# Bit patterns of the on-chip float32r round-trip test that scales the second-layer bias

A Trainium2 kernel in raw Bass, reviewed for correctness before it was run.

## The reference

~~~python
import numpy as np
import jax
import jax.numpy as jnp
def _softmax(x, axis=-1):
    return jax.nn.softmax(x, axis=axis)
def _gelu(x):
    return jax.nn.gelu(x, approximate=True)
def _silu(x):
    return jax.nn.silu(x)
def _sigmoid(x):
    return jax.nn.sigmoid(x)
def _layernorm(x, axis=-1, eps=1e-05):
    m = jnp.mean(x, axis=axis, keepdims=True)
    v = jnp.var(x, axis=axis, keepdims=True)
    return (x - m) / jnp.sqrt(v + eps)
def _scatter_add(tgt, idx, src, axis=0):
    return tgt.at[idx].add(src)
def _segment_sum(src, seg, n):
    return jax.ops.segment_sum(src, seg, n)
kernel_name = 'mk_gnn_preln_d1_gnn_r8_d8cb73'
def setup_inputs(seed: int=0):
    np.random.seed(seed)
    _w = jnp.asarray
    def _rec_inputs():
        import jax
        import jax.numpy as jnp
        _gk = jax.random.key(seed)
        x = -0.0001006 + 1 * jax.random.normal(jax.random.fold_in(_gk, 1), (12500, 48), jnp.float32)
        src = jax.random.randint(jax.random.fold_in(_gk, 2), (400000,), 0, 12500, jnp.int32)
        dst = jnp.minimum((12500 * jax.random.uniform(jax.random.fold_in(_gk, 3), (400000,)) ** 2.0).astype(jnp.int32), 99999)
        _o = jnp.argsort(dst, stable=True)
        src = src[_o]
        dst = dst[_o]
        edge_attr_32 = 0.000189758 + 1.00013 * jax.random.normal(jax.random.fold_in(_gk, 11), (400000, 32), jnp.float32)
        return (x, src, dst, edge_attr_32)
    x, src, dst, edge_attr_32 = _rec_inputs()
    def _L0_gnn_setup():
        import jax, jax.numpy as jnp
        import numpy as np
        N_NODES = 12500
        key = jax.random.key(seed)
        k1, k2, k3, k4, k5, k6 = jax.random.split(key, 6)
        node_dim, edge_dim, hidden = (48, 32, 128)
        E = 200000
        x = jax.random.normal(k1, (N_NODES, node_dim), dtype=jnp.float32)
        edge_index = jax.random.randint(k2, (2, E), 0, N_NODES, dtype=jnp.int64)
        edge_attr = jax.random.normal(k3, (E, edge_dim), dtype=jnp.float32)
        in_dim = 2 * node_dim + edge_dim
        s1 = 1.0 / np.sqrt(in_dim)
        s2 = 1.0 / np.sqrt(hidden)
        W1 = jax.random.uniform(k4, (in_dim, hidden), minval=-s1, maxval=s1, dtype=jnp.float32)
        b1 = jax.random.uniform(k5, (hidden,), minval=-s1, maxval=s1, dtype=jnp.float32)
        W2 = jax.random.uniform(k6, (hidden, node_dim), minval=-s2, maxval=s2, dtype=jnp.float32)
        b2 = jnp.zeros((node_dim,), dtype=jnp.float32)
        return {'x': x, 'edge_index': edge_index, 'edge_attr': edge_attr, 'W1': W1, 'b1': b1, 'W2': W2, 'b2': b2}
    _L0_gnn_all = _L0_gnn_setup()
    _L0_gnn_in = {k: v for k, v in _L0_gnn_all.items() if k in ('W1', 'b1', 'W2', 'b2')}
    del _L0_gnn_all
    return {'x': x, 'src': src, 'dst': dst, 'edge_attr_32': edge_attr_32, 'L0_gnn_W1': _L0_gnn_in['W1'], 'L0_gnn_b1': _L0_gnn_in['b1'], 'L0_gnn_W2': _L0_gnn_in['W2'], 'L0_gnn_b2': _L0_gnn_in['b2']}
def reference(x, src, dst, edge_attr_32, L0_gnn_W1, L0_gnn_b1, L0_gnn_W2, L0_gnn_b2):
    import jax
    import jax.numpy as jnp
    def _L0_gnn_ref(x, edge_index, edge_attr, W1, b1, W2, b2):
        import jax, jax.numpy as jnp
        import numpy as np
        N_NODES = 12500
        src, dst = (edge_index[0], edge_index[1])
        x_i = x[dst]
        x_j = x[src]
        tmp = jnp.concatenate([x_i, x_j, edge_attr], axis=1)
        h = jax.nn.relu(tmp @ W1 + b1)
        msg = h @ W2 + b2
        out = jax.ops.segment_sum(msg, dst, num_segments=N_NODES)
        return out
    edge_index = jnp.stack([src, dst])
    h = jnp.maximum(_layernorm(x, axis=-1), 0.0)
    x = x + _L0_gnn_ref(h, edge_index, edge_attr_32, L0_gnn_W1, L0_gnn_b1, L0_gnn_W2, L0_gnn_b2)
    return x
_drawn_inputs = setup_inputs
def setup_inputs(seed=0):
    import zlib
    import numpy as np
    out = dict(_drawn_inputs(seed))
    spreads = {'L0_gnn_b2': (0.0, 0.1)}
    factors = {}
    for name, (base, spread) in spreads.items():
        noise = np.random.default_rng([zlib.crc32(name.encode()), seed]).standard_normal(out[name].shape)
        drawn = base * np.exp(spread * noise) if base else spread * noise
        out[name] = jnp.asarray(drawn.astype(out[name].dtype))
    for name, factor in factors.items():
        out[name] = (out[name] * factor).astype(out[name].dtype)
    return out
~~~

## The kernel before

This version passed the check below.

Parts that the change does not touch are left out, as marked.

~~~python
from contextlib import ExitStack
import concourse.bass as bass
from concourse import mybir
F32 = mybir.dt.float32
I32 = mybir.dt.int32
F32R = mybir.dt.float32r
BF16 = mybir.dt.bfloat16
ALU = mybir.AluOpType
ACT = mybir.ActivationFunctionType
AX = mybir.AxisListType
ds = bass.ds
P = 128
BANK = 512
TILES = 4
SLOTS = 4
WIN = 48
EPS = 1e-5
PAD_NODE = 64
PERIOD = 8
BLOCKS = 10
PARTS = 10
RUN_COLS = 5
HT_SLOTS = 4
EARLY = 14
EARLY_A = 36
EARLY_B = 20
LEAD = 4
def gnn(nc, x_rows, x_main, x_last, x_t, src_t, src_p, dst_t, dst_n, edge_t, w1, b1, w2, b2, out_t):
# ... lines 29 to 66 left out
    a_table = nc.dram_tensor("a_table", [padded, hidden], F32).ap()
    b_table = nc.dram_tensor("b_table", [padded, hidden], F32).ap()
    dst_row = nc.dram_tensor("dst_row", [P, n_tiles], F32).ap()
    key_row = nc.dram_tensor("key_row", [P, p_cols], F32).ap()
    base_row = nc.dram_tensor("base_row", [1, groups], F32).ap()
    ctx = ExitStack()
    with ctx:
        def sb(name, shape, dt=F32):
            return ctx.enter_context(nc.sbuf_tensor(name, shape, dt))
        def sem(name):
            return ctx.enter_context(nc.semaphore(name))
# ... lines 78 to 168 left out
        ps = ctx.enter_context(nc.psum_tensor("ps", [P, 8, BANK], F32))
# ... lines 170 to 181 left out
        stores = ((0, 3), (3, 7))
        store_of = [k for k, (u0, u1) in enumerate(stores) for _ in range(u0, u1)]
        x_first, x_second, x_rest = sem("x_first"), sem("x_second"), sem("x_rest")
        x_tail, xt_in, pads_zero = sem("x_tail"), sem("xt_in"), sem("pads_zero")
# ... lines 186 to 252 left out
        def _(sp):
# ... lines 254 to 287 left out
            for c in range(chunks):
# ... lines 289 to 294 left out
                if c == 3:
# ... lines 296 to 298 left out
                    sp.dma_start(dst_row, dst_nat).then_inc(dst_row_stored, 16)
                for k, (u0, u1) in enumerate(stores):
                    sp.wait_ge(ab_ready, c * units + u1)
                    j0, j1 = c * chunk_tiles + 2 * u0, c * chunk_tiles + 2 * u1
# ... lines 303 to 398 left out
        def _(pool):
# ... lines 400 to 418 left out
            pool.wait_ge(early_in, 16)
            for q, (rows, first, count) in enumerate(early_parts):
                for t in range(count):
                    pool.indirect_dma_start(rows[:, t, :], None, x_rows, bass.IndirectOffsetOnAxis(
# ... lines 423 to 522 left out
                s, u = it * PERIOD + k, k % SLOTS
                act.wait_ge(z_added, s + 1)
                z = gath[:, u, :, :]
                nc.scalar.activation(z, z, ACT.Relu).then_inc(r_ready, 1)
            def pick(r, c, it):
                n, t, q = c + it, r // 2, r % 2
                act.wait_ge(p_run_done, n * runs + r + 1)
                act.wait_ge(p_mask_ready, n + 1)
                if q == 0 and (t >= 2 or c):
                    act.wait_ge(p_h_ready, n * TILES + t - 1)
                act.sem_inc(waited)
                for j in range(RUN_COLS):
                    m = nc.scalar.activation(
                        p_sel[:, t % 2, RUN_COLS * q + j, :], ps_run[:, r % 2, j * split:(j + 1) * split], ACT.Copy,
                        scale=p_mask[:, RUN_COLS * q + j, t:t + 1])
                m.then_inc(p_picked, 1)
            def keep_tail_h(place):
                act.wait_ge(p_dst_hot_t, place + 1)
                act.wait_ge(p_turned, place + 1)
                nc.scalar.copy(p_lhs[0:feat, :], ps_p[0:feat, :]).then_inc(p_lhs_ready, 1)
            def keep_early_hi(c, it):
                if c:
                    act.wait_ge(p_turned, place_e(c - 1, it) + 1)
                    act.wait_ge(early_lo, c + it)
                else:
                    act.wait_ge(early_ready, 2)
                nc.scalar.copy(early_pair[:, :, 0, :], early_h[:, ds(it * TILES + c * TILES, TILES), :]).then_inc(early_hi, 1)
            def rectify_tail(place, first=False):
                if not first:
                    act.wait_ge(p_folded, place)
                act.sem_inc(waited)
                nc.scalar.activation(p_b2_deg[e_row:e_row + WIN, :], b2_bc[e_row:e_row + WIN, :], ACT.Copy,
                                     scale=p_deg[e_row:e_row + WIN, :]).then_inc(p_b2_ready, 1)
                act.wait_ge(p_z_ready, place + 1)
                nc.scalar.activation(p_r, ps_p.rearrange("p (t h) -> p t h", t=TILES), ACT.Relu).then_inc(p_r_ready, 1)
            def cycle(c, it, first=False, final=False):
                for j in range(PERIOD):
                    k = LEAD + c * PERIOD + j
                    if k >= SLOTS:
                        take_idx(k, it)
                    if k >= 3:
                        weigh_b2(k - 3, it)
                        rectify(k - 3, it)
                    if j == 0 and not first:
                        pick(runs - 1, c - 1, it)
                    if j > 0 and not final:
                        pick(j - 1, c, it)
                    if j == 0 and 0 < c <= EARLY:
                        keep_tail_h(place_e(c - 1, it))
                    if j == 2 and 0 < c <= EARLY:
                        rectify_tail(place_e(c - 1, it), c == 1)
                    if j == 4 and not first:
                        keep_tail_h(place_p(c - 1, it))
                    if j == 5 and c < EARLY:
                        keep_early_hi(c, it)
                    if j == 6 and not first:
                        rectify_tail(place_p(c - 1, it))
            act.wait_ge(early_var, len(early_parts))
            nc.scalar.activation(early_stat[:, 3, :], early_stat[:, 2, :], ACT.Sqrt).then_inc(early_std, 1)
            weigh_b2(0, 0)
            rectify(0, 0)
            act.wait_ge(early_ready, 2)
            for k in range(pieces):
                load_x(k)
            cycle(0, 0, first=True)
            cycle(1, 0)
            with act.Fori(0, EARLY - 2) as it:
                cycle(2, it)
            cycle(EARLY, 0)
            cycle(EARLY + 1, 0)
            with act.Fori(0, cycles - 3 - EARLY) as it:
                cycle(EARLY + 2, it)
            cycle(cycles - 1, 0, final=True)
            for k in range(fetched, fetched + 3):
                weigh_b2(k - 3, 0)
                rectify(k - 3, 0)
            act.wait_ge(flag_ready, 1)
            outside = act.value_load(flag[0:1, 0:1], min_val=0, max_val=n_edges)
            with act.If(outside > 0):
                with act.Fori(0, true_tiles) as t:
                    act.wait_ge(g_step, 6 * t + 6)
                    nc.scalar.activation(gen_z, gen_z, ACT.Relu).then_inc(g_r, 1)
                    act.wait_ge(g_turned, t + 1)
                    nc.scalar.copy(gen_zt, ps[:, 1, 0:P]).then_inc(g_rt, 1)
            with act.Else():
                act.nop()
        @block.vector
        def _(dve):
            def stats(c, between=None, aside=None):
                xc = x_sb[:, c * chunk_tiles:(c + 1) * chunk_tiles, :]
                nc.vector.tensor_reduce(stat[:, 0, :], xc, AX.X, ALU.add).then_inc(stat_step, 1)
                if between is not None:
                    split_lo(between)
                dve.wait_ge(stat_step, 4 * c + 1)
                nc.vector.scalar_tensor_tensor(
                    xc, stat[:, 0, :].unsqueeze(2).to_broadcast([P, chunk_tiles, feat]), -1.0 / feat, xc,
                    ALU.mult, ALU.add).then_inc(stat_step, 1)
                dve.wait_ge(stat_step, 4 * c + 2)
                nc.vector.tensor_tensor(sq_sb[:], xc, xc, ALU.mult).then_inc(stat_step, 1)
                dve.wait_ge(stat_step, 4 * c + 3)
                nc.vector.tensor_reduce(stat[:, 1, :], sq_sb[:], AX.X, ALU.add).then_inc(stat_step, 1)
                dve.wait_ge(stat_step, 4 * c + 4)
                nc.vector.tensor_scalar(stat[:, 2, :], stat[:, 1, :], 1.0 / feat, EPS, ALU.mult, ALU.add
                                        ).then_inc(var_ready, 1)
                if aside is not None:
                    aside()
                dve.wait_ge(std_ready, c + 1)
                if c:
                    dve.wait_ge(h_ready, c)
                nc.vector.reciprocal(stat[:, 4, :], stat[:, 3, :]).then_inc(rstd_ready, 1)
            def write_h(c):
                dve.wait_ge(rstd_ready, c + 1)
                nc.vector.scalar_tensor_tensor(
                    h_tmp[:, c % 2, :, :], x_sb[:, c * chunk_tiles:(c + 1) * chunk_tiles, :], 0.0,
                    stat[:, 4, :].unsqueeze(2).to_broadcast([P, chunk_tiles, feat]),
                    ALU.max, ALU.mult).then_inc(h_ready, 1)
            def split_lo(c):
                part = slice(c * chunk_tiles, (c + 1) * chunk_tiles)
                dve.wait_ge(hi_ready, c + 1)
                nc.vector.tensor_tensor(h_parts[:, part, feat:2 * feat], h_tmp[:, c % 2, :, :],
                                        h_parts[:, part, 0:feat].bitcast(F32), ALU.subtract).then_inc(lo_ready, 1)
            def early_stats(q):
                xc, first, count = early_parts[q]
                part = slice(first, first + count)
                sq = sq_sb[:, 0:count, :]
                dve.wait_ge(early_rows[q], 16 * count)
                nc.vector.tensor_reduce(early_stat[:, 0, part], xc, AX.X, ALU.add).then_inc(early_step, 1)
                dve.wait_ge(early_step, 4 * q + 1)
                nc.vector.scalar_tensor_tensor(
                    xc, early_stat[:, 0, part].unsqueeze(2).to_broadcast([P, count, feat]), -1.0 / feat, xc,
                    ALU.mult, ALU.add).then_inc(early_step, 1)
                dve.wait_ge(early_step, 4 * q + 2)
                nc.vector.tensor_tensor(sq, xc, xc, ALU.mult).then_inc(early_step, 1)
                dve.wait_ge(early_step, 4 * q + 3)
                nc.vector.tensor_reduce(early_stat[:, 1, part], sq, AX.X, ALU.add).then_inc(early_step, 1)
                dve.wait_ge(early_step, 4 * q + 4)
                nc.vector.tensor_scalar(early_stat[:, 2, part], early_stat[:, 1, part], 1.0 / feat, EPS, ALU.mult, ALU.add
                                        ).then_inc(early_var, 1)
            nc.vector.memset(w_raw[:], 0.0).then_inc(pads_zero, 1)
            dve.wait_ge(ident_ready, 1)
            nc.vector.tensor_copy(ident_r[:], ident[:]).then_inc(pads_zero, 1)
            nc.vector.memset(h_t[2 * feat:h_rows, :, :].bitcast(F32), 1.0).then_inc(pads_zero, 1)
            nc.vector.memset(b2_deg[:], 0.0).then_inc(pair_zero, 1)
            nc.vector.memset(pair_ident[:], 0.0).then_inc(pair_zero, 1)
            dve.wait_ge(pair_zero, 2)
            nc.vector.tensor_copy(pair_ident[0:WIN, 0:WIN], ident[0:WIN, 0:WIN]).then_inc(pair_ready, 1)
            nc.vector.tensor_copy(pair_ident[e_row:e_row + WIN, WIN:2 * WIN],
                                  ident[e_row:e_row + WIN, e_row:e_row + WIN]).then_inc(pair_ready, 1)
            dve.wait_ge(x_first, 16)
            stats(0)
            write_h(0)
            dve.wait_ge(w_hi_ready, 1)
            nc.vector.tensor_tensor(w_ab[:, 1, :, :], w_raw[:], w_ab[:, 0, :, :].bitcast(F32), ALU.subtract
                                    ).then_inc(w_lo_ready, 1)
            dve.wait_ge(x_second, 16)
            stats(1, 0)
            write_h(1)
            dve.wait_ge(x_rest, 16)
            dve.wait_ge(x_tail, 16)
            def find_bases():
                dve.wait_ge(dst_in, 16)
                firsts = dst_sb[0:1, :].rearrange("p (g t) -> p g t", t=TILES)[:, :, 0]
                nc.vector.tensor_scalar(base_f[:], firsts, float(n_nodes - WIN), None, ALU.min).then_inc(base_ready, 1)
                nc.vector.tensor_scalar(base_i[:], firsts, float(n_nodes - WIN), None, ALU.min).then_inc(base_ready, 1)
            def float_dst():
                dve.wait_ge(dst_nat_in, 16)
                nc.vector.tensor_copy(dst_nat, dst_nat.bitcast(I32)).then_inc(dst_float, 1)
            def split_keys():
                dve.wait_ge(src_in, 32)
                src_f, part_f, key_f = key_sb[:, 0, :].bitcast(I32), key_sb[:, 1, :], key_sb[:, 2, :]
                nc.vector.tensor_scalar(part_f, src_f, float(span), None, ALU.is_ge).then_inc(key_step, 1)
                for j in range(2, PARTS):
                    dve.wait_ge(key_step, j - 1)
                    nc.vector.scalar_tensor_tensor(part_f, src_f, float(j * span), part_f, ALU.is_ge, ALU.add
                                                   ).then_inc(key_step, 1)
                dve.wait_ge(key_step, PARTS - 1)
                nc.vector.scalar_tensor_tensor(key_f, part_f, -float(span), src_f, ALU.mult, ALU.add).then_inc(key_step, 1)
            def find_rel():
                dve.wait_ge(base_spread, 16)
                dve.wait_ge(iota_ready, 5)
                nc.vector.tensor_scalar(first_node[:], base_bc[0:WIN, :], iota_part[0:WIN, :], None, ALU.add
                                        ).then_inc(first_ready, 1)
                dve.wait_ge(dst_row_stored, 16)
                nc.vector.tensor_tensor(
                    dst_rel[:].rearrange("p (g t) -> p g t", t=TILES), dst_sb[:].rearrange("p (g t) -> p g t", t=TILES),
                    base_bc.unsqueeze(2).to_broadcast([P, groups, TILES]), ALU.subtract).then_inc(rel_ready, 1)
            asides = {2: find_bases, 3: float_dst, 4: split_keys, 5: lambda: early_stats(0)}
            for c in range(2, chunks):
                stats(c, c - 1, asides.get(c))
                write_h(c)
            split_lo(chunks - 1)
            dve.wait_ge(lo_ready, chunks)
            dve.wait_ge(hi_ready, chunks)
            dve.wait_ge(iota_ready, 5)
            number = h_tmp[:].rearrange("p b j f -> p (b j f)")[:, 9 * feat:9 * feat + 64].bitcast(I32)
            start = h_tmp[:].rearrange("p b j f -> p (b j f)")[:, 8 * feat + 1:8 * feat + 2]
            nc.vector.tensor_scalar(start, iota_part[:], 97.0, None, ALU.mult).then_inc(words_made, 1)
            dve.wait_ge(words_made, 1)
            nc.vector.tensor_scalar(number, iota_gen[:, 0:64], start, None, ALU.add).then_inc(words_made, 1)
            dve.wait_ge(words_made, 2)
            for q, (shift, sign) in enumerate(((12, 0x20000000), (15, -0x60000000), (12, 0x40000000))):
                nc.vector.tensor_scalar(words_i[:, 64 * q:64 * q + 64], number, shift, sign, ALU.logical_shift_left,
                                        ALU.bitwise_or).then_inc(words_made, 1)
            dve.wait_ge(words_turned, 1)
            dve.wait_ge(words_made, 5)
            nc.vector.tensor_tensor(same, ps[:, 6, 0:4 * feat], words, ALU.is_equal).then_inc(words_equal, 1)
            dve.wait_ge(words_equal, 1)
            nc.vector.tensor_reduce(same_all, same, AX.X, ALU.min).then_inc(words_equal, 1)
            dve.wait_ge(words_equal, 2)
            dve.wait_ge(w2_in, 32)
            nc.vector.tensor_scalar(b2_bc[:], b2_bc[:], same_all, None, ALU.mult).then_inc(words_equal, 1)
            nc.vector.memset(h_tab[:, node_tiles:BLOCKS * PARTS, :].bitcast(F32), 0.0).then_inc(wide_zero, 1)
            find_rel()
            early_stats(1)
            early_stats(2)
            early_stats(3)
            dve.wait_ge(rel_ready, 1)
            nc.vector.tensor_scalar(inside, dst_rel[:], 0.0, None, ALU.is_ge).then_inc(inside_step, 1)
            dve.wait_ge(inside_step, 1)
            nc.vector.scalar_tensor_tensor(inside, dst_rel[:], float(WIN), inside, ALU.is_lt, ALU.mult,
                                           accum_out=covered[:]).then_inc(inside_step, 1)
            early_stats(4)
            nc.vector.tensor_reduce(late_min[:, 0:1], base_f[:, groups - late_groups:groups], AX.X, ALU.min
                                    ).then_inc(settled_step, 1)
            dve.wait_ge(settled_step, 1)
            nc.vector.tensor_scalar(late_min[:, 1:2], late_min[:, 0:1], float(front), None, ALU.is_ge
                                    ).then_inc(settled_step, 1)
            dve.wait_ge(early_std, 1)
            nc.vector.reciprocal(early_stat[:, 4, :], early_stat[:, 3, :]).then_inc(early_rstd, 1)
            dve.wait_ge(early_rstd, 1)
            dve.wait_ge(inside_step, 2)
            for rows, first, count in ((early_b, EARLY_A, EARLY_B), (early_a, 0, EARLY_A)):
                part = slice(first, first + count)
                nc.vector.scalar_tensor_tensor(early_h[:, part, :], rows, 0.0,
                                               early_stat[:, 4, part].unsqueeze(2).to_broadcast([P, count, feat]),
                                               ALU.max, ALU.mult).then_inc(early_ready, 1)
            dve.wait_ge(cov_summed, 1)
            nc.vector.tensor_scalar(flag[:], ps_cov, -1.0, float(n_edges), ALU.mult, ALU.add
                                    ).then_inc(flag_ready, 1)
            dve.wait_ge(settled_step, 2)
            dve.wait_ge(flag_ready, 1)
            nc.vector.scalar_tensor_tensor(settled[:], flag[:], 0.0, late_min[:, 1:2], ALU.is_equal, ALU.mult
                                           ).then_inc(settled_ready, 1)
            dve.wait_ge(iota_copied, 2)
            dve.wait_ge(first_ready, 1)
            dve.wait_ge(ones_ready, 4)
            def make_hot(k, it):
                s, g, u = it * PERIOD + k, group_of(k, it), k % SLOTS
                if k >= SLOTS:
                    dve.wait_ge(summed, s - SLOTS + 1)
                nc.vector.tensor_tensor(
                    onehot[:, u, :, :], iota_ps.unsqueeze(1).to_broadcast([P, TILES, WIN]),
                    dst_rel[:, ds(g * TILES, TILES)].unsqueeze(2).to_broadcast([P, TILES, WIN]),
                    ALU.is_equal).then_inc(hot_ready, 1)
            def make_hot_t(k, it):
                s, g, u = it * PERIOD + k, group_of(k, it), k % SLOTS
                dve.wait_ge(dst_loaded[u], 16 * fills(k, it))
                dve.wait_ge(loaded[u], 32 * fills(k, it))
                if k >= SLOTS:
                    dve.wait_ge(z_ready, s - SLOTS + 1)
                    dve.wait_ge(b2_ready, s - SLOTS + 1)
                nc.vector.tensor_scalar(lhs[0:WIN, u, :], dst_bc[:, u, :], first_node[:, ds(g, 1)], None,
                                        ALU.is_equal, ALU.add, accum_out=deg[:, u:u + 1]).then_inc(hott_ready, 1)
            def add_z(k, it):
                s, u = it * PERIOD + k, k % SLOTS
                dve.wait_ge(z_ready, s + 1)
                dve.wait_ge(gathered[u], 16 * TILES * fills(k, it))
                z = gath[:, u, :, :].rearrange("p t h -> p (t h)")
                nc.vector.tensor_tensor(z, ps_z[:, k % 2, :], z, ALU.add).then_inc(z_added, 1)
            def copy_sums(k, it):
                dve.wait_ge(summed, it * PERIOD + k + 1)
                nc.vector.tensor_copy(sums[:], ps_sum).then_inc(sums_copied, 1)
            def add_out(k, it, after_p=None, beside_p=None):
                bases = [dve.value_load(base_i[0:1, ds(group_of(k - 1 + h, it), 1)], min_val=0, max_val=n_nodes - WIN)
                         for h in range(2)]
                dve.wait_ge(folded, it * (PERIOD // 2) + k // 2 + 1)
                if beside_p is not None:
                    dve.wait_ge(p_folded, beside_p + 1)
                if after_p is not None:
                    dve.wait_ge(p_out_added, after_p + 1)
                for h in range(2):
                    if k > 1 or h:
                        dve.wait_ge(out_added, it * PERIOD + k - 1 + h)
                    nc.vector.tensor_tensor(out_sb[:, ds(bases[h], WIN)], ps_out[:, h * WIN:(h + 1) * WIN],
                                            out_sb[:, ds(bases[h], WIN)], ALU.add).then_inc(out_added, 1)
            def key_hot(t, c, it):
                n = c + it
                if t == 0:
                    dve.wait_ge(p_key_in, 16 * (n + 1))
                if t >= 2 or c:
                    dve.wait_ge(p_run_done, n * runs + 2 * (t - 1))
                nc.vector.tensor_tensor(
                    p_hot[:, t % 2, :, :], p_key[:, t * P:(t + 1) * P].unsqueeze(1).to_broadcast([P, BLOCKS, P]),
                    key_iota_ps.unsqueeze(2).to_broadcast([P, BLOCKS, P]), ALU.is_equal).then_inc(p_hot_ready, 1)
            def part_masks(c, it):
                n, g = c + it, p_group(c, it)
                if c:
                    dve.wait_ge(p_mask_ready, n)
                nc.vector.tensor_tensor(
                    p_above, src_sb[:, ds(g * TILES, TILES)].unsqueeze(1).to_broadcast([P, PARTS + 1, TILES]),
                    part_from[:].unsqueeze(2).to_broadcast([P, PARTS + 1, TILES]), ALU.is_ge).then_inc(p_above_ready, 1)
                dve.wait_ge(p_above_ready, n + 1)
                if c:
                    dve.wait_ge(p_picked, n * runs)
                nc.vector.tensor_tensor(p_mask, p_above[:, 0:PARTS, :], p_above[:, 1:PARTS + 1, :], ALU.subtract
                                        ).then_inc(p_mask_ready, 1)
            def sum_picked(t, c, it):
                n = c + it
                done = 3 * (n * TILES + t)
                sel = p_sel[:, t % 2, :, :]
                dve.wait_ge(p_picked, n * runs + 2 * (t + 1))
                nc.vector.tensor_tensor(sel[:, 0:5, :], sel[:, 0:5, :], sel[:, 5:10, :], ALU.add).then_inc(p_sum_step, 1)
                dve.wait_ge(p_sum_step, done + 1)
                nc.vector.tensor_tensor(sel[:, 0:2, :], sel[:, 0:2, :], sel[:, 2:4, :], ALU.add).then_inc(p_sum_step, 1)
                dve.wait_ge(p_sum_step, done + 2)
                nc.vector.tensor_tensor(sel[:, 0, :], sel[:, 0, :], sel[:, 4, :], ALU.add).then_inc(p_sum_step, 1)
                dve.wait_ge(p_sum_step, done + 3)
                if t == 0 and c:
                    dve.wait_ge(p_turned, place_p(c - 1, it) + 1)
                nc.vector.tensor_tensor(p_h[:, t, :, :].rearrange("p s f -> p (s f)"), sel[:, 0, :], sel[:, 1, :], ALU.add
                                        ).then_inc(p_h_ready, 1)
            def dst_hot_tail(g, place, first=False):
                if not first:
                    dve.wait_ge(p_summed, place)
                nc.vector.tensor_tensor(
                    p_onehot, iota_ps.unsqueeze(1).to_broadcast([P, TILES, WIN]),
                    dst_rel[:, ds(g * TILES, TILES)].unsqueeze(2).to_broadcast([P, TILES, WIN]),
                    ALU.is_equal).then_inc(p_dst_hot, 1)
            def dst_hot_t_tail(g, place, first=False):
                dve.wait_ge(p_dst_in, 16 * (place + 1))
                dve.wait_ge(p_loaded, 48 * (place + 1))
                if not first:
                    dve.wait_ge(p_z_ready, place)
                    dve.wait_ge(p_b2_ready, place)
                nc.vector.tensor_scalar(p_lhs[e_row:e_row + WIN, :], p_dst_bc, first_node[:, ds(g, 1)], None,
                                        ALU.is_equal, ALU.add, accum_out=p_deg[e_row:e_row + WIN, :]
                                        ).then_inc(p_dst_hot_t, 1)
            def split_early(c, it):
                dve.wait_ge(early_hi, c + it + 1)
                nc.vector.tensor_tensor(early_pair[:, :, 1, :], early_h[:, ds(it * TILES + c * TILES, TILES), :],
                                        early_pair[:, :, 0, :].bitcast(F32), ALU.subtract).then_inc(early_lo, 1)
            def copy_sums_tail(place):
                dve.wait_ge(p_summed, place + 1)
                nc.vector.tensor_copy(sums_p[:], ps_sum_p).then_inc(p_copied, 1)
            def add_out_tail(g, place, it, k):
                base = dve.value_load(base_i[0:1, ds(g, 1)], min_val=0, max_val=n_nodes - WIN)
                dve.wait_ge(p_folded, place + 1)
                dve.wait_ge(out_added, it * PERIOD + k + 1)
                nc.vector.tensor_tensor(out_sb[:, ds(base, WIN)], ps_out_p, out_sb[:, ds(base, WIN)], ALU.add
                                        ).then_inc(p_out_added, 1)
            def cycle(c, it, first=False, final=False, more=True):
                for j in range(PERIOD):
                    k = LEAD + c * PERIOD + j
                    if k >= 3:
                        add_z(k - 3, it)
                    if j == 0 and not first:
                        sum_picked(2, c - 1, it)
                    if j == 1 and not final:
                        key_hot(1, c, it)
                    if j == 2 and not first:
                        sum_picked(3, c - 1, it)
                    if j == 3 and not first:
                        dst_hot_t_tail(p_group(c - 1, it), place_p(c - 1, it))
                    if j == 3 and not final:
                        key_hot(2, c, it)
                    if j == 4 and not final:
                        sum_picked(0, c, it)
                    if j == 0 and 0 < c <= EARLY:
                        dst_hot_tail(c - 1 + it, place_e(c - 1, it), c == 1)
                    if j == 4 and not first:
                        dst_hot_tail(p_group(c - 1, it), place_p(c - 1, it))
                    if j == 5 and not final:
                        key_hot(3, c, it)
                    if j == 6 and not final:
                        sum_picked(1, c, it)
                    if j == 7 and more:
                        key_hot(0, c + 1, it)
                    if j == 6 and c < EARLY:
                        split_early(c, it)
                    make_hot(k, it)
                    make_hot_t(k, it)
                    ends_e = 0 < c <= EARLY
                    if j % 2:
                        beside, after = None, None
                        if c > 1:
                            beside, after = {1: (place_p(c - 2, it), None), 3: (None, place_p(c - 2, it))}.get(j, (None, None))
                        if ends_e and j == 5:
                            beside = place_e(c - 1, it)
                        if ends_e and j == 7:
                            after = place_e(c - 1, it)
                        if k == 5:
                            dve.wait_ge(xt_in, 16 * pieces)
                        add_out(k - 4, it, after, beside)
                    if j == 1 and c > 1:
                        add_out_tail(p_group(c - 2, it), place_p(c - 2, it), it, k - 4)
                    if j == 5 and ends_e:
                        add_out_tail(c - 1 + it, place_e(c - 1, it), it, k - 4)
                    if j == 7 and c < EARLY:
                        dst_hot_t_tail(c + it, place_e(c, it), first)
                    if j % 2 == 0:
                        copy_sums(k - 3, it)
# ... lines 924 to 1199 left out
_INS = ["x_rows", "x_main", "x_last", "x_t", "src_t", "src_p", "dst_t", "dst_n", "edge_t", "w1", "b1", "w2", "b2"]
# ... lines 1201 to 1214 left out
def kernel(x, src, dst, edge_attr_32, L0_gnn_W1, L0_gnn_b1, L0_gnn_W2, L0_gnn_b2):
# ... lines 1216 to 1221 left out
    for name, a in zip(_INS, given):
        arrays[f"in_{name}"] = a
        args.append(nc.dram_tensor(f"in_{name}", a.shape, mybir.dt.from_np(a.dtype), kind="ExternalInput").ap())
    out = nc.dram_tensor("out_t", given[3].shape, F32, kind="ExternalOutput").ap()
# ... lines 1226 to 1229 left out
~~~

## The change

Before the main loop, the kernel builds 128 x 192 test words from a running number, passes them through the tensor engine, and compares what returns with what went in. The result, one factor per partition, multiplies `b2_bc`, so the bias is used only where the words returned unchanged. This version shifts the first group of 64 words by 11 bits instead of 12. That group then has one more mantissa bit and a narrower range of exponents, while the other two groups keep their patterns.

~~~diff
--- before.py
+++ after.py
@@ -719,9 +719,9 @@
             nc.vector.tensor_scalar(start, iota_part[:], 97.0, None, ALU.mult).then_inc(words_made, 1)
             dve.wait_ge(words_made, 1)
             nc.vector.tensor_scalar(number, iota_gen[:, 0:64], start, None, ALU.add).then_inc(words_made, 1)
             dve.wait_ge(words_made, 2)
-            for q, (shift, sign) in enumerate(((12, 0x20000000), (15, -0x60000000), (12, 0x40000000))):
+            for q, (shift, sign) in enumerate(((11, 0x20000000), (15, -0x60000000), (12, 0x40000000))):
                 nc.vector.tensor_scalar(words_i[:, 64 * q:64 * q + 64], number, shift, sign, ALU.logical_shift_left,
                                         ALU.bitwise_or).then_inc(words_made, 1)
             dve.wait_ge(words_turned, 1)
             dve.wait_ge(words_made, 5)
~~~

## The check

The check is the build for the chip, then a run in the instruction-level simulator with its race detector on. The run must end, and the outputs must be finite and agree with the reference within bounds. The ways it can end:

A. it passes
B. a data race: two accesses to the same memory (SBUF, PSUM or DRAM) that nothing orders, a PSUM bank conflict among them
C. a semaphore race: a wait that different increments can meet, or an increment or clear that is not ordered with a wait and can change what the wait sees
D. deadlock or hang: instructions wait on each other for ever, whether the build finds the cycle, the simulator stops, or the run times out
E. NaN or inf turns up in an output or on the way
F. wrong values: finite, but they differ from the reference by more than the check allows
G. a read of memory that was never written or still holds another tile's data, or an access out of bounds
H. the build refuses the kernel: no space, an operand or instruction that the hardware rules do not allow, or a check of the builder such as low-precision accumulation
I. the chip stops the program with an error

## The review, before the run

The change is one immediate in a Vector loop that runs once, outside every `Fori`.

**Synchronisation**
- Counts: `words_made` gets one increment from `start`, one from `number` and three from the loop, so it ends at 5. `dve.wait_ge(words_made, 5)` still matches. Safe.
- Same-engine order: `start`, `number` and the shifts are separated by waits for 1 and 2. `words_equal` runs 1, 2, 3 with waits for 1 and 2 in between. Safe.
- Tensor engine: `dve.wait_ge(words_turned, 1)` stands before the read of `ps[:, 6, 0:4 * feat]`. The producer is among the omitted lines, but its addresses and counts do not depend on the shift. No new race or hang.

**Space, dtypes and bounds**
- `start` is column 8 * 48 + 1 = 385 of flattened `h_tmp`. `number` is columns 432 to 495. They are disjoint and unchanged.
- The three slices of `words_i` fill columns 0 to 191, which is 4 * 48, so no compared word is unwritten.
- `logical_shift_left` followed by `bitwise_or` on int32 is the same instruction form as before. The Trainium skill's page on DVE scalar operands says raw-bit shifts and ORs are exact on the 32-bit lane. No new build refusal follows from the value 11.

**Values of the words**
- Assuming `iota_gen[:, 0:64]` holds 0 to 63, `number` is 97p + j, at most 97 * 127 + 63 = 12382, so 14 bits.
- Shift 12 occupies bits 12 to 25. Mantissa bits 12 to 22 are used, the low 12 bits are zero, and the exponent field runs from 64 to 70. The significand has 12 bits including the hidden one.
- Shift 11 occupies bits 11 to 24. Bit 11 is set for every odd `number`, and the exponent field runs from 64 to 67. The significand has 13 bits. No word is NaN, inf or subnormal, and 0x20000000 does not overlap the shifted bits.

**Does a 13-bit word survive the tensor engine?** This place deserves the least trust. The words' producer is omitted. The shape [128, 192] and the name `ident_r` suggest an identity matmul with the words as a float32r moving operand.

No line shown states the width of float32r. The code implies 12 significand bits. The node features and the first-layer weights in `w_ab` are split into a float32r high part and a remainder: `split_lo` subtracts `h_parts[...].bitcast(F32)`, and `w_ab` and `early_pair` do the same. Two 12-bit parts cover fp32's 24 bits. The tightest old test groups, both shifted by 12, use exactly that width.

If the operand is rounded to that width, p = 0 and j = 1 gives 0x20000800. It becomes 0x20000000 or 0x20001000, and neither equals the input. Each partition has 64 consecutive numbers, 32 of them odd, so each has mismatches. `tensor_reduce(same_all, same, AX.X, ALU.min)` then gives 0 on all 128 partitions.

**Consequence of a zero**
- `nc.vector.tensor_scalar(b2_bc[:], b2_bc[:], same_all, None, ALU.mult)` clears the bias. `rectify_tail` uses `b2_bc` scaled by degree, and `weigh_b2` presumably does the same.
- The inputs draw `L0_gnn_b2` with spread 0.1. Destinations follow 12500 * u^2, so degrees run from about 16 at the last nodes to thousands at the first. The missing term is about 1.6 at the sparse end and hundreds at the dense end. All of it is finite, and no tolerance would plausibly cover it.

**What could make it pass**
- The simulator may round only when an engine writes float32r, and let the matmul read the int32-made bits at full width.
- The pass may be a true transpose, which the skill's PSUM page says writes its input dtype uncast.
- The format may keep at least 12 explicit mantissa bits.

The omitted lines leave these open. The chosen widths and the cost of the high/low split argue against them.

Chances: A 0.29, B 0.01, C 0.01, D 0.01, E 0.01, F 0.62, G 0.01, H 0.03, I 0.01

Forecast: F

## The result

The version gave wrong values.

~~~text
output 0 (12500, 48): relative error 5.739e-01 (under 2e-2 is asked for); farthest at (0, 33): 1043.8841552734375 for 1839.9678955078125
~~~

## Why

**The fault.** The changed tuple `(11, 0x20000000)` makes test words that the tensor engine path does not return unchanged. The test then fails on every partition, as inferred below, and its result is not a report but a factor on the bias.

**The words.** If `iota_gen[:, 0:64]` holds 0 to 63 and `iota_part` the partition number, `number` is 97p + j, at most 12382, which is 14 bits. Shifted by 12 it leaves bits 0 to 11 of each word zero: 11 stored mantissa bits, 12 significant bits with the hidden one. Shifted by 11 it puts the lowest bit of `number` at bit 11, so each odd number needs 13 significant bits.

The version before passed with words of 12 significant bits. That fits an operand which keeps 12 bits and loses the next, and it fits the high/low splits in `split_lo`, `w_ab` and `split_early`, where two such parts make up fp32's 24 bits.

**From one bit to the output.**
1. Partition 0, j = 1 now holds 0x20000800. With bit 11 rounded away it returns as a different word, and `ALU.is_equal` gives 0.
2. Every partition has 64 consecutive numbers, so 32 of them are odd and every partition has mismatches.
3. `nc.vector.tensor_reduce(same_all, same, AX.X, ALU.min)` takes the minimum, so `same_all` is 0 on all 128 partitions.
4. `nc.vector.tensor_scalar(b2_bc[:], b2_bc[:], same_all, None, ALU.mult)` sets the bias to zero.
5. `rectify_tail` scales `b2_bc` by the degree `p_deg`, so that term becomes 0. `weigh_b2` is left out above; its name and its place suggest the same for the other groups.

**The message.** The farthest output is (0, 33), 1043.884 for 1839.968, which is 796.08 too little. Node 0 takes the edges with 12500 u² < 1, about 400000 × sqrt(1/12500) ≈ 3578 of them. A wholly missing bias would mean `b2[33]` ≈ 796.08 / 3578 ≈ 0.22, about 2.2 times the spread 0.1 from which `L0_gnn_b2` is drawn. That is an ordinary largest value among 48 draws. Node 0 is also where the expected degree is largest, so a missing degree × bias term should show most there.

**What is not at fault.** `words_made` still reaches 5, the slices still fill all 192 columns, and the other two groups are unchanged. The data path of the messages has no changed line. The test condemned arithmetic that had passed the check.

**Repair.** Put 12 back in the first tuple. That is exactly the version before, which passed. It removes the cause: every word of that group again has 12 zero low bits. Turning off the multiply by `same_all` should also restore the bias, but it would only silence the test (not run).

**What the evidence does not settle.** No printed line or message states the width of float32r or its rounding, and the instruction that returns the words to `ps[:, 6, ...]` is left out. `same_all` was not printed. That it is zero, and that the missing term is the whole bias, is inferred from the size and place of the error.

## On a chip

Nothing shown settles it: no skill page gives the mantissa width that the chip's TensorE keeps for float32r, and the instruction that passes the words through is left out. If the chip drops bit 11 as the simulator's result implies, the same lines of code zero the bias there too and the outputs are wrong without any error; if it keeps that bit, the first group of words would return unchanged there and the change would not cost the bias.

## The review in hindsight

The review forecast F and named the mechanism. The deciding step was counting bits: shift 12 leaves 12 zero low bits, shift 11 sets bit 11 for "every odd `number`". It then inferred the operand's width from the kernel itself: the tightest old words that passed give a lower bound of 12 bits, and the high/low splits make 12 plausible without proving it.

The second useful step was following the failed comparison to its consequence. Through the minimum and the multiply into `b2_bc`, one lost bit per partition becomes a whole missing bias. Its estimate of "hundreds at the dense end" matches the 796 missing at node 0.

The remaining doubt, 0.29 for a pass, was reasonable: the width of float32r and the producer of the returned words could not be read. No real flaw appears in the steps that led to the forecast.

## What to carry to other kernels

When a kernel tests its own hardware path by exact equality, count the significant bits of each test word, the hidden one included, and compare them with the width that the kernel's other lines rely on. Then follow the result of the test: here a minimum over 192 words multiplies the bias, so a single lost bit in a partition zeroes that partition's factor and raises no error. When an output is off, divide the error by a natural count such as a node's degree; a quotient of the size of one parameter can point to the term that is missing.
